# A change to a kernel

A Trainium2 kernel in raw Bass. Each change is traced through the code before it is run; then its result is given, and at the end why.

## The inputs

From the reference program:

~~~python
kernel_name = 'mk_adaln_d1_jaxref_r4_30b40e'
~~~

The reference program's inputs, by name, type and shape:

~~~text
L0_attn_x: float32 [2, 2048, 256]
L0_attn_qkv_w: float32 [768, 256]
L0_attn_out_proj_w: float32 [256, 256]
L0_attn_out_gate_w: float32 [256, 256]
L0_attn_out_gate_b: float32 [256]
L0_attn_decay_param: float32 [8]
L0_attn_conv_w: float32 [256, 1, 4]
L0_attn_conv_b: float32 [256]
L0_attn_pw_w: float32 [256, 256]
L0_attn_gate_w: float32 [256, 512]
L0_attn_w1: float32 [704, 256]
L0_attn_w2: float32 [704, 256]
L0_attn_w3: float32 [256, 704]
L0_attn_norm1_w: float32 [256]
L0_attn_norm2_w: float32 [256]
L0_ffn_router_w: float32 [256, 8]
L0_ffn_router_b: float32 [8]
L0_ffn_expert_w: float32 [8, 256, 256]
L0_ffn_expert_b: float32 [8, 256]
L0_c: float32 [2, 256]
L0_wmod: float32 [256, 1536]
~~~

## The kernel

This version passes the check below. Parts that the changes do not touch are left out, as marked.

~~~python
from contextlib import ExitStack
import concourse.bass as bass
from concourse import mybir
ALU = mybir.AluOpType
ACT = mybir.ActivationFunctionType
F32 = mybir.dt.float32
F32R = mybir.dt.float32r
P = 128
BATCH, SEQ, HID = 2, 2048, 256
KC = HID // P
HEADS, TAPS, INTER, EXPERTS = 8, 4, 704, 8
TILE = 512
BLK = TILE // P
# ... lines 14 to 16 left out
HALO = TAPS - 1
LN_EPS, RMS_EPS = 1e-5, 1e-6
W_QKV = 0
W_PW = W_QKV + KC * 3 * HID
W_GATE = W_PW + KC * HID
W_OUT = W_GATE + KC * HID
# ... lines 23 to 28 left out
C_N1, C_N2, C_CW, C_CB, C_GB, C_DEC, C_C, C_RW, C_RB = 0, 2, 4, 12, 14, 16, 18, 22, 38
C_COLS = 46
K_ID, K_HS, K_HX = 0, 128, 144
# ... lines 32 to 35 left out
K_COLS = K_TOK + BATCH * SEQ // P
# ... lines 37 to 41 left out
def count(n, per, k):
    return per * n + k
def reuse(eng, sem, value):
    if isinstance(value, int) and value <= 0:
        return
    eng.wait_ge(sem, value)
def build(nc, x, wall, wexp, wmod, params, consts, ebias, out, rec):
    with ExitStack() as ctx:
# ... lines 50 to 53 left out
        bank = [ctx.enter_context(nc.psum_tensor(f"bank{i}", [P, TILE], F32)) for i in range(8)]
        small = bank[3]
        w_hi, w_lo = sb("w_hi", [P, W_COLS], F32R), sb("w_lo", [P, W_COLS], F32R)
        par, con = sb("par", [P, C_COLS]), sb("con", [P, K_COLS])
        ident = con[:, K_ID:K_ID + P]
        head_sum = con[:, K_HS:K_HS + 16].rearrange("p (f h) -> p f h", f=KC)
        head_spread = con[0:32, K_HX:K_HX + 2 * P].rearrange("p (f m) -> p f m", f=KC)
# ... lines 61 to 65 left out
        esq = sb("esq", [P, KC, TILE])
        hn = sb("hn", [P, KC, HALO + TILE])
        halo = [sb(f"halo{p}", [P, KC, HALO]) for p in range(2)]
        a_hi, a_lo = sb("a_hi", [P, KC, TILE], F32R), sb("a_lo", [P, KC, TILE], F32R)
        s_hi, s_lo = sb("s_hi", [P, KC, TILE], F32R), sb("s_lo", [P, KC, TILE], F32R)
        l_hi, l_lo = sb("l_hi", [P, KC, TILE], F32R), sb("l_lo", [P, KC, TILE], F32R)
        t_hi, t_lo = sb("t_hi", [P, KC, TILE], F32R), sb("t_lo", [P, KC, TILE], F32R)
        n_hi, n_lo = sb("n_hi", [P, KC, TILE], F32R), sb("n_lo", [P, KC, TILE], F32R)
        p_hi, p_lo = sb("p_hi", [P, 2, TILE], F32R), sb("p_lo", [P, 2, TILE], F32R)
        cbuf = sb("cbuf", [P, KC, TILE])
        th = sb("th", [P, KC, TILE])
        qb, kb = sb("qb", [P, KC, TILE]), sb("kb", [P, KC, TILE])
        vb, kvb = sb("vb", [P, KC, TILE]), sb("kvb", [P, KC, TILE])
        x2 = sb("x2", [P, KC, TILE])
# ... lines 80 to 88 left out
        ve1, ve2 = sb("ve1", [P, BLK]), sb("ve2", [P, BLK])
        rs1, rs2 = sb("rs1", [P, BLK]), sb("rs2", [P, BLK])
        nm1, nm2 = sb("nm1", [P, BLK]), sb("nm2", [P, BLK])
        mse1, mse2 = sb("mse1", [P, BLK]), sb("mse2", [P, BLK])
        rms1, rms2 = sb("rms1", [P, BLK]), sb("rms2", [P, BLK])
# ... lines 94 to 97 left out
        recT = sb("recT", [32, TILE])
        dec = sb("dec", [P, KC])
        kss_c = [sb(f"kss_c{p}", [P, KC]) for p in range(2)]
        kvs_c = [sb(f"kvs_c{p}", [P, KC]) for p in range(2)]
        csil = sb("csil", [P, KC * BATCH])
        cth = sb("cth", [P, KC * BATCH])
        hgb = sb("hgb", [P, KC])
# ... lines 105 to 157 left out
        SP_ = 40
# ... lines 159 to 182 left out
        def is_first(n):
            return isinstance(n, int) and n == 0
# ... lines 185 to 196 left out
        def _(sp):
# ... lines 198 to 207 left out
            def step(n, j, p):
                if has(n + 1):
                    q, jq = (1, j) if p == 0 else (0, j + 1)
                    src = tile_of(sp, x_flat, HID, q, jq)
# ... lines 212 to 224 left out
        def _(pe):
            mm = pe.matmul
# ... lines 227 to 241 left out
            def product(out_, terms, done, start=True, stop=True):
                k, last_ = 0, None
                todo = [(wh, ah) for wh, wl, ah, al in terms] + [(wl, ah) for wh, wl, ah, al in terms] + [
                    (wh, al) for wh, wl, ah, al in terms]
                for k, (a, b) in enumerate(todo):
                    last_ = mm(out_, a, b, start=start and k == 0, stop=stop and k == len(todo) - 1)
                if done is not None:
                    last_.then_inc(done, 1)
                return last_
            def dense(out_, base, width, a, hi, lo, done):
                product(out_, [(w(w_hi, base, kc, width, a), w(w_lo, base, kc, width, a), hi[:, kc, :], lo[:, kc, :])
                               for kc in range(KC)], done)
            def rows_of(bk, col, done):
                for b in range(BLK):
                    last_ = mm(bk[:, b * P:(b + 1) * P], col[:, b:b + 1].to_broadcast([P, P]), ident, start=True, stop=True)
                last_.then_inc(done, 1)
            def sums(src, done):
                for b in range(BLK):
                    for f in range(KC):
                        last_ = mm(small[:, b:b + 1], src[:, f, b * P:(b + 1) * P], ones[:, 0:1],
                                   start=f == 0, stop=f == KC - 1)
# ... lines 263 to 281 stand in the diff
                def chunk(c):
                    if not back:
                        return
                    if c == 0:
                        pe.wait_ge(s["hn2_hi"], count(m, KC, KC))
                        pe.wait_ge(s["hn2_lo"], count(m, KC, KC))
                        reuse(pe, s["x1_ready"], count(m, 2, 0))
# ... lines 289 to 294 left out
                def w3(c):
# ... lines 296 to 301 left out
                    for f in range(KC):
                        product(bank[4 + f][:, :],
# ... lines 304 to 307 left out
                if front:
                    pe.wait_ge(s["hn_hi"], count(n, KC, KC))
# ... lines 310 to 337 stand in the diff
                        pe.wait_ge(s["hn2"], count(m, KC, KC))
                    for f in range(KC):
                        for b in range(BLK):
                            last_ = pe.transpose(bank[4 + f][:, b * P:(b + 1) * P], ht[:, b, f * P:(f + 1) * P], ident)
                        last_.then_inc(s["hT_ps"], 1)
# ... lines 343 to 351 stand in the diff
                    if back:
                        pe.wait_ge(s["ms2"], count(m, 1, 1))
                    for b in range(BLK):
                        for f in range(KC):
# ... lines 356 to 386 stand in the diff
                    for b in range(BLK):
                        last_ = pe.transpose(small[0:32, b * P:(b + 1) * P], rec_tok[:, 32 * b:32 * b + 32], ident)
                    last_.then_inc(s["recT_ps"], 1)
# ... lines 390 to 401 stand in the diff
                if front:
# ... lines 403 to 429 stand in the diff
                if back:
                    pe.wait_ge(s["y_ready"], count(m, KC, KC))
# ... lines 432 to 483 left out
        def _(act):
            A = act.activation
            act.wait_ge(s["par_in"], 16)
            A(cth[:, :], par[:, C_C:C_C + 4], ACT.Tanh, scale=0.5).then_inc(s["hc_th"], 1)
            A(dec[:, :], par[:, C_DEC:C_DEC + KC], ACT.Tanh, scale=0.5).then_inc(s["hc_th"], 1)
            def norm1(n, p):
                act.wait_ge(s["ln1_nm"], count(n, 1, 1))
                reuse(act, s["t_ps"], count(n, KC, 0))
                for b in range(BLK):
# ... lines 493 to 504 stand in the diff
                    act.wait_ge(s["h_ready"], count(n, KC, f + 1))
                    A(hn[:, f, HALO:], h[p][:, f, :], ACT.Square).then_inc(s["sq_ready"], 1)
# ... lines 507 to 512 stand in the diff
                  ACT.Copy).then_inc(s["w_hi_done"], 1)
            def round_hi(n, dst, src, ready, done):
                for f in range(KC):
                    act.wait_ge(ready, count(n, KC, f + 1))
                    A(dst[:, f, :], src[:, f, :], ACT.Copy).then_inc(done, 1)
            round_hi(0, a_hi, hn[:, :, HALO:], s["hn_ready"], s["hn_hi"])
            def step(n, j, p):
                m, m2 = n - 1, n - 2
                front, back, late, head = has(n), has(m), has_late(n), has(n + 1)
                q, jq = (1, j - 1) if p == 0 else (0, j)
                def gate(c):
                    if not back:
                        return
                    act.wait_ge(s["a_ps"], count(m, CHUNKS, c + 1))
                    reuse(act, s["gate_a"], count(m, CHUNKS, c - 1))
                    A(tha[:, c % 2, :], bank[6][:, :], ACT.Tanh, scale=0.5).then_inc(s["th_a"], 1)
                def split(c):
                    if not back:
                        return
                    act.wait_ge(s["prod"], count(m, CHUNKS, c + 1))
# ... lines 533 to 549 stand in the diff
                    act.wait_ge(s["x1_ready"], count(m2, 2, 2))
                    act.dma_start(dst[:, :, HID:2 * HID], x1[:, :, :]).then_inc(s["x1_stored"], 16)
                    for b in range(BLK):
# ... lines 553 to 603 stand in the diff
                        A(x2[:, f, :], x2[:, f, :], ACT.Copy, scale=mod[:, 4 + f, q:q + 1]).then_inc(s["x2g"], 1)
                gate(4)
                if front:
                    round_hi(n, t_hi, kvb, s["o_ready"], s["o_hi"])
                split(4)
                if back:
                    src = tile_of(act, x_flat, HID, q, jq)
                    if late:
# ... lines 612 to 629 stand in the diff
            for i in range(4):
                act.wait_ge(we_in[i], 16)
                A(w_hi[:, i * PIECE:(i + 1) * PIECE], stage[i][:, :, :].rearrange("p f t -> p (f t)"),
                  ACT.Copy).then_inc(s["we_hi_done"], 1)
            def body(t, i, r):
                act.wait_ge(s["tr_ps"], t + 1)
                reuse(act, s["y_e_ps"], t - RING + 1)
                A(hs_hi[r], bank[r][:, 0:HID], ACT.Copy).then_inc(s["th_hi"], 1)
            slots(act, body)
        @block.vector
        def _(dve):
            TT, TS, STT = dve.tensor_tensor, dve.tensor_scalar, dve.scalar_tensor_tensor
# ... lines 642 to 685 left out
                dve.tensor_copy(sbt[:, b, :], bank[b][:, 0:HID]).then_inc(s["prep"], 1)
# ... lines 687 to 695 left out
            STT(out=mod[:, 4:6, :], in0=mod[:, 4:6, :], scalar=-1.0, in1=mods[:, :, :], op0=ALU.add,
                op1=ALU.mult).then_inc(s["prep"], 1)
            STT(out=gbt[:, :, :], in0=gbt[:, :, :], scalar=-1.0, in1=gneg, op0=ALU.add, op1=ALU.mult).then_inc(s["mod_done"], 1)
            def rms1_in(n):
                dve.wait_ge(s["st1_ps"], count(n, 1, 1))
                TS(mse1[:, :], small[:, 0:BLK], 1.0 / HID, RMS_EPS, ALU.mult, ALU.add).then_inc(s["ms1"], 1)
            def norm_h(n, p):
                if is_first(n):
                    dve.wait_ge(s["prep"], 7)
# ... lines 705 to 711 stand in the diff
                dve.tensor_copy(halo[p][:, :, :], hn[:, :, TILE:TILE + HALO]).then_inc(s["halo_in"], 1)
            rms1_in(0)
            norm_h(0, 0)
            for i, (a, m) in enumerate(PIECES):
# ... lines 716 to 721 stand in the diff
                q = 1 - p
                def glu(c):
                    if not back:
                        return
                    dve.wait_ge(s["th_a"], count(m, CHUNKS, c + 1))
                    reuse(dve, s["p_lo_done"], count(m, CHUNKS, c - 1))
                    STT(out=gated[:, c % 2, :], in0=tha[:, c % 2, :], scalar=1.0, in1=bank[6][:, :], op0=ALU.add,
                        op1=ALU.mult).then_inc(s["gate_a"], 1)
                    dve.wait_ge(s["b_ps"], count(m, CHUNKS, c + 1))
# ... lines 731 to 740 stand in the diff
                        TS(esq[:, f, :], esq[:, f, :], 1.0, None, ALU.min).then_inc(em, 1)
                    for f in range(KC):
                        dve.wait_ge(em, count(n, KC, f + 1))
                        STT(out=dst[:, f, :], in0=bank[bk[f]][:, :], scalar=0.0, in1=esq[:, f, :], op0=ALU.max,
                            op1=ALU.add).then_inc(done, 1)
                def scan(buf, carry, done):
                    for f in range(KC):
                        dve.tensor_tensor_scan(buf[:, f, :], dec[:, f:f + 1].to_broadcast([P, TILE]), buf[:, f, :],
                                               carry[:, f:f + 1], ALU.mult, ALU.add).then_inc(done, 1)
                    for f in range(KC):
                        dve.wait_ge(done, count(n, KC, f + 1))
                        dve.tensor_copy(carry[:, f:f + 1], buf[:, f, TILE - 1:TILE]).then_inc(s["carry"], 1)
                def conv(taps):
                    for t in taps:
                        for f in range(KC):
                            tap = par[:, C_CW + f * TAPS + t:C_CW + f * TAPS + t + 1]
                            src = hn[:, f, t:t + TILE]
                            if t == 0:
                                last = TS(cbuf[:, f, :], src, tap, par[:, C_CB + f:C_CB + f + 1], ALU.mult, ALU.add)
                            else:
                                dve.wait_ge(s["conv"], count(n, KC * TAPS, KC * (t - 1) + f + 1))
                                last = STT(out=cbuf[:, f, :], in0=src, scalar=tap, in1=cbuf[:, f, :], op0=ALU.mult, op1=ALU.add)
                            last.then_inc(s["conv"], 1)
                if back:
                    for f in range(KC):
                        dve.wait_ge(s["thm"], count(m, KC, f + 1))
# ... lines 767 to 779 stand in the diff
                        dve.wait_ge(s["y_ps"], count(m2, 2, i + 1))
                        TT(x1[:, 2 * i:2 * i + 2, :], bank[6 + i][:, :].rearrange("p (b d) -> p b d", b=2),
                           x1[:, 2 * i:2 * i + 2, :], ALU.add).then_inc(s["x1_ready"], 1)
# ... lines 783 to 794 stand in the diff
                        stats1(n + 1, j, 1)
# ... lines 796 to 851 stand in the diff
                    low(n, t_lo, kvb, t_hi, s["o_hi"], s["o_lo"])
                glu(4)
                if front:
                    for f in range(KC):
                        dve.wait_ge(s["thg"], count(n, KC, f + 1))
# ... lines 857 to 877 stand in the diff
                k[0] += 1
                ins.then_inc(s["route"], 1)
# ... lines 880 to 882 left out
            best, esum, gate, best_rank, pos, slot_f, lane_f, gate_hi = (by_blk[:, i, :] for i in range(8))
            dve.wait_ge(s["lg"], TILES)
# ... lines 885 to 926 left out
            for g in range(NBLK // BLK):
# ... lines 928 to 935 left out
                for v, val in enumerate((tok, gate, None)):
                    dst = slot_oh_all[:, (g % 2) * BLK:(g % 2 + 1) * BLK, v * SP_:(v + 1) * SP_]
# ... lines 938 to 956 left out
            def low(t, i, r):
                dve.wait_ge(s["th_hi"], t + 1)
                reuse(dve, s["y_e_ps"], t - RING + 1)
                TT(hs_lo[r], bank[r][:, 0:HID], hs_hi[r].bitcast(F32), ALU.subtract).then_inc(s["th_lo"], 1)
# ... lines 961 to 985 left out
        def _(pool):
            TT = pool.tensor_tensor
            pool.memset(mhalf[:, :], -0.5).then_inc(s["mhalf_set"], 1)
            pool.wait_ge(s["mhalf_set"], 1)
            def rsqrt(n, dst, src, ready, done, per=1):
                pool.wait_ge(ready, count(n, per, per))
                TT(dst[:, :], src[:, :], mhalf[:, :], ALU.pow).then_inc(done, 1)
            def low(n, dst, src, hi, ready, done):
                for f in range(KC):
                    pool.wait_ge(ready, count(n, KC, f + 1))
# ... lines 996 to 1002 stand in the diff
                def split(c):
                    if not back:
                        return
# ... lines 1006 to 1018 stand in the diff
                    TT(ht[:, :, :], ht[:, :, :], sbt[:, p:p + 1, :].to_broadcast([P, BLK, HID]), ALU.add).then_inc(s["ht_add"], 1)
                if front:
                    if back:
                        pool.wait_ge(s["hn2_lo"], count(m, KC, KC))
                    for f in range(KC):
# ... lines 1024 to 1052 stand in the diff
                        pool.wait_ge(s["att"], count(n, KC, f + 1))
                        pool.wait_ge(s["loc_lo"], count(n, KC, KC))
                        TT(cbuf[:, f, :], cbuf[:, f, :], qb[:, f, :], ALU.subtract).then_inc(s["dmix"], 1)
                    pool.wait_ge(s["dmix"], count(n, KC, KC))
                    for f in range(KC):
                        pool.wait_ge(s["att_lo"], count(n, KC, f + 1))
                        TT(qb[:, f, :], qb[:, f, :], h[p][:, f, :], ALU.add).then_inc(s["hatt"], 1)
            pipeline(pool, step)
            h1 = rec
            for r in range(RING):
                pool.memset(rows_in[r], 0.0).then_inc(s["g_clear"], 1)
            pool.wait_ge(s["g_clear"], RING)
# ... lines 1065 to 1083 left out
def kernel(L0_attn_x, L0_attn_qkv_w, L0_attn_out_proj_w, L0_attn_out_gate_w, L0_attn_out_gate_b, L0_attn_decay_param,
# ... lines 1085 to 1101 left out
        rows(L0_attn_w1, (HID, INTER_PAD)), rows(L0_attn_w2, (HID, INTER_PAD)), rows(L0_attn_w3, (INTER_PAD, HID))], axis=1))
# ... lines 1103 to 1111 left out
        np.broadcast_to(np.asarray(L0_ffn_router_b), (P, EXPERTS))], axis=1))
# ... lines 1113 to 1115 left out
    for f in range(KC):
        for r in range(P):
            head = (f * P + r) // per_head
# ... lines 1119 to 1135 left out
~~~

## The check

Each version is built for the chip and then run in the instruction-level simulator with its race detector on. The run must end, and the outputs must be finite and agree with the reference within bounds. A version can fail by a data race, a semaphore race, a deadlock, NaN or inf, wrong values, a read of memory that it has not written, or a refusal by the build. The simulator fills memory that was never written with NaN and refuses most reads of bytes that still belong to an earlier tile.

## Change 1, to the kernel above

~~~diff
--- before.py
+++ after.py
@@ -263,19 +263,23 @@
                 last_.then_inc(done, 1)
             def head_t(n):
                 pe.wait_ge(s["xn_ready"], count(n, BLK, BLK))
-                for f, bk in ((0, 2), (1, 0)):
-                    reuse(pe, s["v_ready"] if f == 0 else s["loc"], count(n - 1, KC, KC if f == 0 else 1) if not is_first(n) else 0)
+                for f, bk in ((0, 0), (1, 2)):
+                    if not is_first(n):
+                        pe.wait_ge(s["loc" if f else "q_ready"], count(n - 1, KC, KC - f))
                     for b in range(BLK):
                         last_ = pe.transpose(bank[bk][:, b * P:(b + 1) * P], xn[:, b, f * P:(f + 1) * P], ident)
                     last_.then_inc(s["t_ps"], 1)
             def head_sums(n):
                 pe.wait_ge(s["sq_ready"], count(n, KC, KC))
+                if not is_first(n):
+                    pe.wait_ge(s["recT_ready"], count(n - 1, 1, 1))
                 sums(hn[:, :, HALO:], s["st1_ps"])
             def head_rows(n):
                 pe.wait_ge(s["rms1_ready"], count(n, 1, 1))
+                pe.wait_ge(s["h_ready"], count(n, KC, 1))
                 if not is_first(n):
-                    pe.wait_ge(s["loc"], count(n - 1, KC, KC))
-                rows_of(bank[1], rms1, s["r1_ps"])
+                    pe.wait_ge(s["o_ready"], count(n - 1, KC, KC))
+                rows_of(bank[0], rms1, s["r1_ps"])
             def step(n, j, p):
                 m, m2 = n - 1, n - 2
                 front, back, late, head = has(n), has(m), has_late(n), has(n + 1)
@@ -310,28 +314,34 @@
                     pe.wait_ge(s["hn_lo"], count(n, KC, KC))
                     if is_first(n):
                         pe.wait_ge(s["w_lo_done"], -(-W_PW // PIECE))
-                    dense(bank[0][:, :], W_QKV, 3 * HID, HID, a_hi, a_lo, s["k_ps"])
+                    else:
+                        pe.wait_ge(s["att_hi"], count(m, KC, 1))
+                    dense(bank[2][:, :], W_QKV, 3 * HID, HID, a_hi, a_lo, s["k_ps"])
                     reuse(pe, s["thm"], count(n, KC, -1))
                     dense(bank[1][:, :], W_QKV, 3 * HID, HID + P, a_hi, a_lo, s["k_ps"])
                     reuse(pe, s["thm"], count(n, KC, 0))
-                    dense(bank[2][:, :], W_QKV, 3 * HID, 0, a_hi, a_lo, s["q_ps"])
+                    dense(bank[0][:, :], W_QKV, 3 * HID, 2 * HID, a_hi, a_lo, s["v_ps"])
                 if back:
                     pe.wait_ge(s["sq2"], count(m, KC, KC))
-                    pe.wait_ge(s["recT_ready"], count(m, 1, 1))
+                    if front:
+                        pe.wait_ge(s["ms1"], count(n, 1, 1))
+                    else:
+                        pe.wait_ge(s["recT_ready"], count(m, 1, 1))
                     sums(kvb, s["st2_ps"])
                 if front:
                     pe.wait_ge(s["k_ready"], count(n, KC, 1))
-                    dense(bank[0][:, :], W_QKV, 3 * HID, P, a_hi, a_lo, s["q_ps"])
-                    pe.wait_ge(s["k_ready"], count(n, KC, 2))
-                    dense(bank[1][:, :], W_QKV, 3 * HID, 2 * HID, a_hi, a_lo, s["v_ps"])
+                    dense(bank[2][:, :], W_QKV, 3 * HID, 2 * HID + P, a_hi, a_lo, s["v_ps"])
                 if back:
                     pe.wait_ge(s["rms2_ready"], count(m, 1, 1))
                     reuse(pe, s["y_ready"], count(m, KC, 0))
                     rows_of(bank[4], rms2, s["r2_ps"])
                 if front:
-                    pe.wait_ge(s["q_ready"], count(n, KC, 1))
-                    dense(bank[2][:, :], W_QKV, 3 * HID, 2 * HID + P, a_hi, a_lo, s["v_ps"])
+                    pe.wait_ge(s["k_ready"], count(n, KC, 2))
+                    dense(bank[1][:, :], W_QKV, 3 * HID, 0, a_hi, a_lo, s["q_ps"])
+                    pe.wait_ge(s["v_ready"], count(n, KC, 1))
+                    dense(bank[0][:, :], W_QKV, 3 * HID, P, a_hi, a_lo, s["q_ps"])
                 chunk(0)
+                chunk(1)
                 if late:
                     pe.wait_ge(s["ht_add"], count(m2, 1, 1))
                     if back:
@@ -343,9 +353,9 @@
                 if front:
                     pe.wait_ge(s["s_hi_done"], count(n, KC, KC))
                     pe.wait_ge(s["s_lo_done"], count(n, KC, KC))
-                    pe.wait_ge(s["q_ready"], count(n, KC, 2))
-                    dense(bank[0][:, :], W_PW, HID, 0, s_hi, s_lo, s["l_ps"])
-                    pe.wait_ge(s["v_ready"], count(n, KC, 1))
+                    pe.wait_ge(s["v_ready"], count(n, KC, 2))
+                    dense(bank[2][:, :], W_PW, HID, 0, s_hi, s_lo, s["l_ps"])
+                    pe.wait_ge(s["q_ready"], count(n, KC, 1))
                     dense(bank[1][:, :], W_PW, HID, P, s_hi, s_lo, s["l_ps"])
                 if late:
                     pe.wait_ge(s["hT_ready"], count(m2, KC, KC))
@@ -356,31 +366,24 @@
                             last_ = mm(small[:, b * EXPERTS:(b + 1) * EXPERTS], hT[:, f, b * P:(b + 1) * P],
                                        par[:, C_RW + f * EXPERTS:C_RW + (f + 1) * EXPERTS], start=f == 0, stop=f == KC - 1)
                     last_.then_inc(s["lg_ps"], 1)
-                chunk(1)
-                if head:
-                    head_t(n + 1)
                 w3(0)
                 chunk(2)
                 if head:
+                    head_t(n + 1)
+                w3(1)
+                if front:
+                    pe.wait_ge(s["qk"], count(n, KC, KC))
                     if late:
                         pe.wait_ge(s["lg"], count(m2, 1, 1))
                     elif back:
                         pe.wait_ge(s["ms2"], count(m, 1, 1))
-                    head_sums(n + 1)
-                w3(1)
-                if front:
-                    pe.wait_ge(s["qk"], count(n, KC, KC))
-                    if head:
-                        pe.wait_ge(s["ms1"], count(n + 1, 1, 1))
-                    elif late:
-                        pe.wait_ge(s["lg"], count(m2, 1, 1))
+                    else:
+                        pe.wait_ge(s["ms1"], 1)
                     for b in range(BLK):
                         for f in range(KC):
                             last_ = mm(small[:, b * HEADS:(b + 1) * HEADS], kb[:, f, b * P:(b + 1) * P],
                                        head_sum[:, f, :], start=f == 0, stop=f == KC - 1)
                     last_.then_inc(s["den_ps"], 1)
-                if head:
-                    head_rows(n + 1)
                 chunk(3)
                 if front:
                     pe.wait_ge(s["den_rec"], count(n, 1, 1))
@@ -390,12 +393,12 @@
                 w3(2)
                 if front:
                     pe.wait_ge(s["recT_ready"], count(n, 1, 1))
+                    pe.wait_ge(s["loc"], count(n, KC, KC))
+                    mm(bank[1][:, :], head_spread[:, 0, :], recT[:, :], start=True, stop=True).then_inc(s["rec_ps"], 1)
                     if head:
-                        pe.wait_ge(s["h_ready"], count(n + 1, KC, KC))
+                        pe.wait_ge(s["h_ready"], count(n + 1, KC, 1))
                     else:
-                        pe.wait_ge(s["loc"], count(n, KC, KC))
-                        pe.wait_ge(s["v_ready"], count(n, KC, KC))
-                    mm(bank[2][:, :], head_spread[:, 0, :], recT[:, :], start=True, stop=True).then_inc(s["rec_ps"], 1)
+                        pe.wait_ge(s["q_ready"], count(n, KC, KC))
                     mm(bank[0][:, :], head_spread[:, 1, :], recT[:, :], start=True, stop=True).then_inc(s["rec_ps"], 1)
                 chunk(4)
                 w3(3)
@@ -403,27 +406,33 @@
                     pe.wait_ge(s["o_hi"], count(n, KC, KC))
                     pe.wait_ge(s["o_lo"], count(n, KC, KC))
                     if head:
-                        pe.wait_ge(s["hn_ready"], count(n + 1, KC, KC))
+                        pe.wait_ge(s["h_ready"], count(n + 1, KC, KC))
                     if is_first(n):
                         pe.wait_ge(s["w_lo_done"], len(PIECES))
-                    dense(bank[1][:, :], W_GATE, HID, 0, t_hi, t_lo, s["g_ps"])
-                    dense(bank[2][:, :], W_GATE, HID, P, t_hi, t_lo, s["g_ps"])
+                    dense(bank[2][:, :], W_GATE, HID, 0, t_hi, t_lo, s["g_ps"])
+                    dense(bank[1][:, :], W_GATE, HID, P, t_hi, t_lo, s["g_ps"])
                 chunk(5)
                 w3(4)
+                if head:
+                    head_sums(n + 1)
                 if front:
                     pe.wait_ge(s["o2_hi"], count(n, KC, KC))
                     pe.wait_ge(s["o2_lo"], count(n, KC, KC))
-                    dense(bank[0][:, :], W_OUT, HID, 0, s_hi, s_lo, s["o_ps"])
-                    pe.wait_ge(s["thg"], count(n, KC, 1))
+                    pe.wait_ge(s["thg"], count(n, KC, KC))
+                    dense(bank[2][:, :], W_OUT, HID, 0, s_hi, s_lo, s["o_ps"])
                     dense(bank[1][:, :], W_OUT, HID, P, s_hi, s_lo, s["o_ps"])
                 w3(5)
+                if head:
+                    head_rows(n + 1)
                 if front:
                     pe.wait_ge(s["loc_hi"], count(n, KC, KC))
                     pe.wait_ge(s["loc_lo"], count(n, KC, KC))
                     pe.wait_ge(s["att_hi"], count(n, KC, KC))
                     pe.wait_ge(s["att_lo"], count(n, KC, KC))
-                    for f in range(KC):
-                        product(bank[1 + f][:, :],
+                    for f, bk in ((0, 1), (1, 0)):
+                        if f == 1 and head:
+                            pe.wait_ge(s["hn_ready"], count(n + 1, KC, KC))
+                        product(bank[bk][:, :],
                                 [(w(w_hi, W_MIX, kc, HID, f * P), w(w_lo, W_MIX, kc, HID, f * P),
                                   (l_hi if kc < KC else t_hi)[:, kc % KC, :], (l_lo if kc < KC else t_lo)[:, kc % KC, :])
                                  for kc in range(2 * KC)], s["m_ps"])
@@ -493,12 +502,13 @@
                     A(xn[:, b, :], xln[p][:, b, :], ACT.Identity, scale=rs1[:, b:b + 1],
                       bias=nm1[:, b:b + 1]).then_inc(s["xn_ready"], 1)
             def head_h(n, p):
-                for f, bk in ((0, 2), (1, 0)):
+                for f, bk in ((0, 0), (1, 2)):
                     act.wait_ge(s["t_ps"], count(n, KC, f + 1))
                     if f == 0 and not (isinstance(n, int) and n < 2):
                         act.wait_ge(s["hatt"], count(n - 2, KC, KC))
                     A(h[p][:, f, :], bank[bk][:, :], ACT.Identity, scale=mod[:, 2 + f, p:p + 1],
                       bias=mod[:, f, p:p + 1]).then_inc(s["h_ready"], 1)
+            def head_sq(n, p):
                 reuse(act, s["conv"], count(n, KC * TAPS, 0))
                 reuse(act, s["halo_in"], count(n, 2, 0))
                 for f in range(KC):
@@ -507,6 +517,7 @@
             act.wait_ge(s["mod_done"], 1)
             norm1(0, 0)
             head_h(0, 0)
+            head_sq(0, 0)
             for i, (a, m) in enumerate(PIECES):
                 act.wait_ge(w_in[i % 4], 16 * (i // 4 + 1))
                 A(w_hi[:, a:a + m], stage[i % 4][:, :, :].rearrange("p f t -> p (f t)")[:, 0:m],
@@ -533,17 +544,25 @@
                     reuse(act, s["w3_used"], count(m, CHUNKS, c - 1))
                     A(p_hi[:, c % 2, :], gated[:, c % 2, :], ACT.Copy).then_inc(s["p_hi_done"], 1)
                 if back:
-                    for f in range(KC):
+                    for f, bk in ((0, 1), (1, 0)):
                         act.wait_ge(s["m_ps"], count(m, KC, f + 1))
-                        A(th[:, f, :], bank[1 + f][:, :], ACT.Tanh, scale=0.5).then_inc(s["thm"], 1)
-                    act.wait_ge(s["o2"], count(m, KC, KC))
+                        A(th[:, f, :], bank[bk][:, :], ACT.Tanh, scale=0.5).then_inc(s["thm"], 1)
+                    act.wait_ge(s["o2_lo"], count(m, KC, KC))
                     for f in range(KC):
                         act.wait_ge(s["x2_ready"], count(m, KC, f + 1))
                         A(kvb[:, f, :], x2[:, f, :], ACT.Square).then_inc(s["sq2"], 1)
                 if front:
-                    for f in range(KC):
+                    for f, bk in ((0, 2), (1, 1)):
                         act.wait_ge(s["k_ps"], count(n, KC, f + 1))
-                        A(esq[:, f, :], bank[f][:, :], ACT.Exp).then_inc(s["ek"], 1)
+                        A(esq[:, f, :], bank[bk][:, :], ACT.Exp).then_inc(s["ek"], 1)
+                    for f, bk in ((0, 0), (1, 2)):
+                        act.wait_ge(s["v_ps"], count(n, KC, f + 1))
+                        A(vb[:, f, :], bank[bk][:, :], ACT.Copy).then_inc(s["v_ready"], 1)
+                    act.wait_ge(s["k_ready"], count(n, KC, 2))
+                    act.wait_ge(s["q_ps"], count(n, KC, 1))
+                    A(esq[:, 0, :], bank[1][:, :], ACT.Exp).then_inc(s["eq"], 1)
+                if back:
+                    round_hi(m, n_hi, kvb, s["hn2"], s["hn2_hi"])
                 if late:
                     dst = tile_of(act, rec_flat, 2 * HID, p, j - 1)
                     act.wait_ge(s["ln2_nm"], count(m2, 1, 1))
@@ -553,51 +572,42 @@
                         A(ht[:, b, :], x1[:, b, :], ACT.Identity, scale=rs2[:, b:b + 1],
                           bias=nm2[:, b:b + 1]).then_inc(s["xn2"], 1)
                 if front:
-                    act.wait_ge(s["q_ps"], count(n, KC, 1))
-                    act.wait_ge(s["k_ready"], count(n, KC, 1))
-                    A(esq[:, 0, :], bank[2][:, :], ACT.Exp).then_inc(s["eq"], 1)
                     act.wait_ge(s["q_ps"], count(n, KC, 2))
-                    act.wait_ge(s["k_ready"], count(n, KC, 2))
                     A(esq[:, 1, :], bank[0][:, :], ACT.Exp).then_inc(s["eq"], 1)
-                    act.wait_ge(s["v_ps"], count(n, KC, 1))
-                    A(vb[:, 0, :], bank[1][:, :], ACT.Copy).then_inc(s["v_ready"], 1)
-                if back:
-                    round_hi(m, n_hi, kvb, s["hn2"], s["hn2_hi"])
+                gate(0)
                 if front:
                     for f in range(KC):
                         act.wait_ge(s["conv"], count(n, KC * TAPS, KC * (TAPS - 1) + f + 1))
                         A(th[:, f, :], cbuf[:, f, :], ACT.Tanh, scale=0.5).then_inc(s["ths"], 1)
-                    act.wait_ge(s["v_ps"], count(n, KC, 2))
-                    A(vb[:, 1, :], bank[2][:, :], ACT.Copy).then_inc(s["v_ready"], 1)
+                split(0)
+                if front:
                     round_hi(n, s_hi, cbuf, s["s_ready"], s["s_hi_done"])
-                gate(0)
+                gate(1)
                 if late:
                     for f in range(KC):
                         act.wait_ge(s["hT_ps"], count(m2, KC, f + 1))
                         A(hT[:, f, :], bank[4 + f][:, :], ACT.Copy).then_inc(s["hT_ready"], 1)
                     act.dma_start(dst[:, :, 0:HID], ht[:, :, :]).then_inc(s["h_stored"], 16)
+                split(1)
+                if front:
+                    for f, bk in ((0, 2), (1, 1)):
+                        act.wait_ge(s["l_ps"], count(n, KC, f + 1))
+                        A(cbuf[:, f, :], bank[bk][:, :], ACT.Copy, scale=0.5).then_inc(s["loc"], 1)
                 if head:
                     norm1(n + 1, 1 - p)
-                split(0)
-                if front:
-                    for f in range(KC):
-                        act.wait_ge(s["l_ps"], count(n, KC, f + 1))
-                        A(cbuf[:, f, :], bank[f][:, :], ACT.Copy, scale=0.5).then_inc(s["loc"], 1)
-                gate(1)
+                gate(2)
+                if front:
+                    round_hi(n, l_hi, cbuf, s["loc"], s["loc_hi"])
+                split(2)
                 if head:
                     head_h(n + 1, 1 - p)
-                split(1)
-                if front:
-                    round_hi(n, l_hi, cbuf, s["loc"], s["loc_hi"])
-                gate(2)
-                split(2)
                 gate(3)
                 if front:
                     act.wait_ge(s["recT_ps"], count(n, 1, 1))
                     A(recT[:, :], small[0:32, :], ACT.Copy).then_inc(s["recT_ready"], 1)
                 split(3)
                 if head:
-                    round_hi(n + 1, a_hi, hn[:, :, HALO:], s["hn_ready"], s["hn_hi"])
+                    head_sq(n + 1, 1 - p)
                 if back:
                     for f in range(KC):
                         act.wait_ge(s["hn2"], count(m, KC, f + 1))
@@ -612,18 +622,21 @@
                         act.wait_ge(s["x1_stored"], count(m2, 16, 16))
                         act.wait_ge(s["h_stored"], count(m2, 16, 16))
                     act.dma_start(x1[:, :, :], src).then_inc(s["xres_in"], 16)
+                if front:
+                    for f, bk in ((0, 2), (1, 1)):
+                        act.wait_ge(s["g_ps"], count(n, KC, f + 1))
+                        A(th[:, f, :], bank[bk][:, :], ACT.Tanh, scale=0.5, bias=hgb[:, f:f + 1]).then_inc(s["thg"], 1)
                 gate(5)
                 if front:
-                    for f in range(KC):
-                        act.wait_ge(s["g_ps"], count(n, KC, f + 1))
-                        A(th[:, f, :], bank[1 + f][:, :], ACT.Tanh, scale=0.5, bias=hgb[:, f:f + 1]).then_inc(s["thg"], 1)
+                    round_hi(n, s_hi, kvb, s["o2"], s["o2_hi"])
                 split(5)
                 if front:
-                    round_hi(n, s_hi, kvb, s["o2"], s["o2_hi"])
-                    for f in range(KC):
+                    for f, bk in ((0, 2), (1, 1)):
                         act.wait_ge(s["o_ps"], count(n, KC, f + 1))
-                        A(qb[:, f, :], bank[f][:, :], ACT.Copy).then_inc(s["att"], 1)
-                    round_hi(n, t_hi, qb, s["att"], s["att_hi"])
+                        A(qb[:, f, :], bank[bk][:, :], ACT.Copy).then_inc(s["att"], 1)
+                        A(t_hi[:, f, :], bank[bk][:, :], ACT.Copy).then_inc(s["att_hi"], 1)
+                if head:
+                    round_hi(n + 1, a_hi, hn[:, :, HALO:], s["hn_ready"], s["hn_hi"])
             pipeline(act, step)
             act.wait_ge(s["route"], 2)
             A(rt[1], rt[0], ACT.Exp).then_inc(s["route_exp"], 1)
@@ -705,7 +718,7 @@
                 dve.tensor_copy(hn[:, :, 0:HALO], halo[p][:, :, :]).then_inc(s["halo_in"], 1)
                 dve.wait_ge(s["r1_ps"], count(n, 1, 1))
                 for f in range(KC):
-                    STT(out=hn[:, f, HALO:], in0=h[p][:, f, :], scalar=par[:, C_N1 + f:C_N1 + f + 1], in1=bank[1][:, :],
+                    STT(out=hn[:, f, HALO:], in0=h[p][:, f, :], scalar=par[:, C_N1 + f:C_N1 + f + 1], in1=bank[0][:, :],
                         op0=ALU.mult, op1=ALU.mult).then_inc(s["hn_ready"], 1)
                 dve.wait_ge(s["hn_ready"], count(n, KC, KC))
                 dve.wait_ge(s["halo_in"], count(n, 2, 1))
@@ -716,6 +729,11 @@
                 dve.wait_ge(s["w_hi_done"], i + 1)
                 TT(w_lo[:, a:a + m], stage[i % 4][:, :, :].rearrange("p f t -> p (f t)")[:, 0:m],
                    w_hi[:, a:a + m].bitcast(F32), ALU.subtract).then_inc(s["w_lo_done"], 1)
+            def low(n, dst, src, hi, ready, done):
+                for f in range(KC):
+                    dve.wait_ge(ready, count(n, KC, f + 1))
+                    TT(dst[:, f, :], src[:, f, :], hi[:, f, :].bitcast(F32), ALU.subtract).then_inc(done, 1)
+            low(0, a_lo, hn[:, :, HALO:], a_hi, s["hn_hi"], s["hn_lo"])
             def step(n, j, p):
                 m, m2 = n - 1, n - 2
                 front, back, late, head = has(n), has(m), has_late(n), has(n + 1)
@@ -731,10 +749,6 @@
                     dve.wait_ge(s["gate_a"], count(m, CHUNKS, c + 1))
                     STT(out=gated[:, c % 2, :], in0=gated[:, c % 2, :], scalar=0.5, in1=bank[7][:, :], op0=ALU.mult,
                         op1=ALU.mult).then_inc(s["prod"], 1)
-                def low(n, dst, src, hi, ready, done):
-                    for f in range(KC):
-                        dve.wait_ge(ready, count(n, KC, f + 1))
-                        TT(dst[:, f, :], src[:, f, :], hi[:, f, :].bitcast(F32), ALU.subtract).then_inc(done, 1)
                 def elu1(bk, dst, e, em, done):
                     for f in range(KC):
                         dve.wait_ge(e, count(n, KC, f + 1))
@@ -767,13 +781,17 @@
                         dve.wait_ge(s["dmix"], count(m, KC, f + 1))
                         STT(out=cbuf[:, f, :], in0=th[:, f, :], scalar=1.0, in1=cbuf[:, f, :], op0=ALU.add,
                             op1=ALU.mult).then_inc(s["umix"], 1)
-                    for f in range(KC):
                         dve.wait_ge(s["umix"], count(m, KC, f + 1))
                         dve.wait_ge(s["hatt"], count(m, KC, f + 1))
                         if f == 0:
                             reuse(dve, s["y_ps"], count(m, 2, 0))
                         STT(out=x2[:, f, :], in0=cbuf[:, f, :], scalar=0.5, in1=qb[:, f, :], op0=ALU.mult,
                             op1=ALU.add).then_inc(s["x2_ready"], 1)
+                if front:
+                    elu1((2, 1), kb, s["ek"], s["ekm"], s["k_ready"])
+                if back:
+                    dve.wait_ge(s["st2_ps"], count(m, 1, 1))
+                    TS(mse2[:, :], small[:, 0:BLK], 1.0 / HID, RMS_EPS, ALU.mult, ALU.add).then_inc(s["ms2"], 1)
                 if late:
                     dve.wait_ge(s["xres_in"], count(m2, 16, 16))
                     for i in range(2):
@@ -783,12 +801,35 @@
                     dve.wait_ge(s["x1_ready"], count(m2, 2, 2))
                     stats(m2, x1, bn2, sm2, dm2, ve2, s["ln2_bn"], s["ln2_ve"])
                 if front:
-                    elu1((0, 1), kb, s["ek"], s["ekm"], s["k_ready"])
-                if back:
-                    dve.wait_ge(s["st2_ps"], count(m, 1, 1))
-                    TS(mse2[:, :], small[:, 0:BLK], 1.0 / HID, RMS_EPS, ALU.mult, ALU.add).then_inc(s["ms2"], 1)
+                    if back:
+                        dve.wait_ge(s["x2_ready"], count(m, KC, KC))
+                    conv((0,))
                 if late:
                     neg_mean(m2, sm2, rs2, nm2, s["ln2_rstd"], s["ln2_nm"])
+                if front:
+                    conv((1,))
+                if back:
+                    dve.wait_ge(s["r2_ps"], count(m, 1, 1))
+                    for f in range(KC):
+                        STT(out=kvb[:, f, :], in0=x2[:, f, :], scalar=par[:, C_N2 + f:C_N2 + f + 1], in1=bank[4][:, :],
+                            op0=ALU.mult, op1=ALU.mult).then_inc(s["hn2"], 1)
+                    low(m, n_lo, kvb, n_hi, s["hn2_hi"], s["hn2_lo"])
+                if front:
+                    conv((2, 3))
+                glu(0)
+                if front:
+                    for f in range(KC):
+                        dve.wait_ge(s["ths"], count(n, KC, f + 1))
+                        STT(out=cbuf[:, f, :], in0=th[:, f, :], scalar=1.0, in1=cbuf[:, f, :], op0=ALU.add,
+                            op1=ALU.mult).then_inc(s["s_ready"], 1)
+                    low(n, s_lo, cbuf, s_hi, s["s_hi_done"], s["s_lo_done"])
+                    elu1((1, 0), qb, s["eq"], s["eqm"], s["q_ready"])
+                glu(1)
+                if front:
+                    dve.wait_ge(s["kv_ready"], count(n, KC, KC))
+                    if is_first(n):
+                        dve.wait_ge(s["prep"], 9)
+                    scan(kb, kss_c[p], s["kss"])
                 if head:
                     dve.wait_ge(s["xn_ready"], count(n, BLK, BLK))
                     if p == 0:
@@ -796,56 +837,25 @@
                     else:
                         stats1(n + 1, j + 1, 0)
                 if front:
-                    if back:
-                        dve.wait_ge(s["x2_ready"], count(m, KC, KC))
-                    conv((0, 1))
-                if back:
-                    dve.wait_ge(s["r2_ps"], count(m, 1, 1))
-                    for f in range(KC):
-                        STT(out=kvb[:, f, :], in0=x2[:, f, :], scalar=par[:, C_N2 + f:C_N2 + f + 1], in1=bank[4][:, :],
-                            op0=ALU.mult, op1=ALU.mult).then_inc(s["hn2"], 1)
-                if front:
-                    conv((2, 3))
-                if back:
-                    low(m, n_lo, kvb, n_hi, s["hn2_hi"], s["hn2_lo"])
-                if front:
-                    for f in range(KC):
-                        dve.wait_ge(s["ths"], count(n, KC, f + 1))
-                        STT(out=cbuf[:, f, :], in0=th[:, f, :], scalar=1.0, in1=cbuf[:, f, :], op0=ALU.add,
-                            op1=ALU.mult).then_inc(s["s_ready"], 1)
-                    elu1((2, 0), qb, s["eq"], s["eqm"], s["q_ready"])
-                    low(n, s_lo, cbuf, s_hi, s["s_hi_done"], s["s_lo_done"])
+                    scan(kvb, kvs_c[p], s["kvs"])
                 if head:
                     neg_mean(n + 1, sm1, rs1, nm1, s["ln1_rstd"], s["ln1_nm"])
-                if front:
-                    dve.wait_ge(s["kv_ready"], count(n, KC, KC))
-                    if is_first(n):
-                        dve.wait_ge(s["prep"], 9)
-                    scan(kb, kss_c[p], s["kss"])
-                glu(0)
-                if front:
-                    scan(kvb, kvs_c[p], s["kvs"])
                 if late:
                     dve.wait_ge(s["lg_ps"], count(m2, 1, 1))
                     dst = logits[:, p, bass.ds((j - 1) * BLK, BLK), :]
                     TT(dst, small[:, 0:BLK * EXPERTS].rearrange("p (b e) -> p b e", e=EXPERTS),
                        par[:, C_RB:C_RB + EXPERTS].rearrange("p (o e) -> p o e", o=1).to_broadcast([P, BLK, EXPERTS]),
                        ALU.add).then_inc(s["lg"], 1)
-                glu(1)
                 glu(2)
-                if head:
-                    rms1_in(n + 1)
                 if front:
                     dve.wait_ge(s["den_ps"], count(n, 1, 1))
                     TS(den[:, :, :], small[:, 0:BLK * HEADS].rearrange("p (b h) -> p b h", h=HEADS), 1e-6, None,
                        ALU.max).then_inc(s["den_max"], 1)
                     dve.wait_ge(s["den_max"], count(n, 1, 1))
                     dve.reciprocal(rec_diag, den[:, :, :]).then_inc(s["den_rec"], 1)
-                if head:
-                    norm_h(n + 1, 1 - p)
                 glu(3)
                 if front:
-                    for f, bk in ((0, 2), (1, 0)):
+                    for f, bk in ((0, 1), (1, 0)):
                         dve.wait_ge(s["qv"], count(n, KC, f + 1))
                         dve.wait_ge(s["rec_ps"], count(n, KC, f + 1))
                         TT(kvb[:, f, :], kvb[:, f, :], bank[bk][:, :], ALU.mult).then_inc(s["o_ready"], 1)
@@ -857,21 +867,25 @@
                         dve.wait_ge(s["dgate"], count(n, KC, f + 1))
                         STT(out=th[:, f, :], in0=th[:, f, :], scalar=1.0, in1=kvb[:, f, :], op0=ALU.add,
                             op1=ALU.mult).then_inc(s["ugate"], 1)
-                    for f in range(KC):
                         dve.wait_ge(s["ugate"], count(n, KC, f + 1))
                         STT(out=kvb[:, f, :], in0=th[:, f, :], scalar=0.5, in1=vb[:, f, :], op0=ALU.mult,
                             op1=ALU.add).then_inc(s["o2"], 1)
+                    low(n, s_lo, kvb, s_hi, s["o2_hi"], s["o2_lo"])
                 glu(5)
-                if front:
-                    low(n, s_lo, kvb, s_hi, s["o2_hi"], s["o2_lo"])
+                if head:
+                    rms1_in(n + 1)
+                if front:
+                    low(n, t_lo, qb, t_hi, s["att_hi"], s["att_lo"])
+                if head:
+                    norm_h(n + 1, 1 - p)
                 if back:
                     dve.wait_ge(s["w3_used"], count(m, CHUNKS, CHUNKS))
                     for f in range(KC):
                         dve.wait_ge(s["x2g"], count(m, KC, f + 1))
                         STT(out=x2[:, f, :], in0=bank[4 + f][:, :], scalar=mod[:, 4 + f, q:q + 1], in1=x2[:, f, :],
                             op0=ALU.mult, op1=ALU.add).then_inc(s["y_ready"], 1)
-                if front:
-                    low(n, t_lo, qb, t_hi, s["att_hi"], s["att_lo"])
+                if head:
+                    low(n + 1, a_lo, hn[:, :, HALO:], a_hi, s["hn_hi"], s["hn_lo"])
             pipeline(dve, step)
             k = [0]
             def routed(ins):
@@ -996,7 +1010,6 @@
                     TT(dst[:, f, :], src[:, f, :], hi[:, f, :].bitcast(F32), ALU.subtract).then_inc(done, 1)
             rsqrt(0, rs1, ve1, s["ln1_ve"], s["ln1_rstd"], 6)
             rsqrt(0, rms1, mse1, s["ms1"], s["rms1_ready"])
-            low(0, a_lo, hn[:, :, HALO:], a_hi, s["hn_hi"], s["hn_lo"])
             def step(n, j, p):
                 m, m2 = n - 1, n - 2
                 front, back, late, head = has(n), has(m), has_late(n), has(n + 1)
@@ -1006,13 +1019,10 @@
                     pool.wait_ge(s["p_hi_done"], count(m, CHUNKS, c + 1))
                     TT(p_lo[:, c % 2, :], gated[:, c % 2, :], p_hi[:, c % 2, :].bitcast(F32),
                        ALU.subtract).then_inc(s["p_lo_done"], 1)
+                if back:
+                    rsqrt(m, rms2, mse2, s["ms2"], s["rms2_ready"])
                 if late:
                     rsqrt(m2, rs2, ve2, s["ln2_ve"], s["ln2_rstd"], 6)
-                if back:
-                    rsqrt(m, rms2, mse2, s["ms2"], s["rms2_ready"])
-                if head:
-                    rsqrt(n + 1, rs1, ve1, s["ln1_ve"], s["ln1_rstd"], 6)
-                if late:
                     pool.wait_ge(s["xn2"], count(m2, BLK, BLK))
                     TT(ht[:, :, :], ht[:, :, :], cbt[:, p:p + 1, :].to_broadcast([P, BLK, HID]), ALU.mult).then_inc(s["ht_mul"], 1)
                     pool.wait_ge(s["ht_mul"], count(m2, 1, 1))
@@ -1024,29 +1034,29 @@
                         pool.wait_ge(s["v_ready"], count(n, KC, f + 1))
                         pool.wait_ge(s["k_ready"], count(n, KC, f + 1))
                         TT(kvb[:, f, :], kb[:, f, :], vb[:, f, :], ALU.mult).then_inc(s["kv_ready"], 1)
+                split(0)
+                split(1)
+                if head:
+                    rsqrt(n + 1, rs1, ve1, s["ln1_ve"], s["ln1_rstd"], 6)
+                if front:
                     pool.wait_ge(s["carry"], count(n, 2 * KC, KC))
                     for f in range(KC):
                         pool.wait_ge(s["q_ready"], count(n, KC, f + 1))
                         TT(kb[:, f, :], kb[:, f, :], qb[:, f, :], ALU.mult).then_inc(s["qk"], 1)
-                split(0)
-                if front:
                     pool.wait_ge(s["carry"], count(n, 2 * KC, 2 * KC))
                     for f in range(KC):
                         TT(kvb[:, f, :], kvb[:, f, :], qb[:, f, :], ALU.mult).then_inc(s["qv"], 1)
-                split(1)
-                if head:
-                    rsqrt(n + 1, rms1, mse1, s["ms1"], s["rms1_ready"])
                 split(2)
                 if front:
                     low(n, l_lo, cbuf, l_hi, s["loc_hi"], s["loc_lo"])
                 split(3)
-                if head:
-                    low(n + 1, a_lo, hn[:, :, HALO:], a_hi, s["hn_hi"], s["hn_lo"])
                 if front:
                     for f in range(KC):
                         pool.wait_ge(s["o_lo"], count(n, KC, f + 1))
                         TT(kvb[:, f, :], kvb[:, f, :], vb[:, f, :], ALU.subtract).then_inc(s["dgate"], 1)
                 split(4)
+                if head:
+                    rsqrt(n + 1, rms1, mse1, s["ms1"], s["rms1_ready"])
                 split(5)
                 if front:
                     for f in range(KC):
~~~

### Trace

1. Hunks in order.
- PE `head_t`: banks 0, 2, with waits on `q_ready`/`loc`. `head_sums` adds `recT_ready`. `head_rows` moves to bank 0, with waits on `h_ready` and `o_ready`.
- PE step: k goes to banks 2, 1; v to 0, 2; q to 1, 0; l to 2, 1; rec to 1, 0; g to 2, 1; o to 2, 1; m to 1, 0. The `small` users (bank 3) are re-ordered: st2, lg, den, recT, st1.
- ACT: `head_sq` is split from `head_h`, v copies move early, and `t_hi` is written straight from PSUM.
- DVE: `low` for `a_lo` moves in from Pool; conv, scan, glu, `rms1_in` and `norm_h` are re-ordered.
- Pool: loses `low` for `a_lo`; the rsqrt calls are re-ordered.

2. Bank 0 over a middle trip n. Sequence: `head_rows(n)` in trip n-1, mix f=1 of m, v f=0 of n, q f=1, `head_t(n+1)` f=0, rec f=1, then `head_rows(n+1)`.
- Mix f=1 overwrites r1 after `hn_ready` of n+1 reaches KC. Closed.
- v f=0 waits `reuse(pe, s["thm"], count(n, KC, 0))` = 2n, all thm through n-1, so the ACT read of bank 0 is over.
- q f=1 waits `v_ready` count 1, the ACT copy of bank 0.
- `head_t(n+1)` f=0 waits `q_ready` count(n, KC, 2). `elu1((1, 0), ...)` reads bank 0 for f=1 in its second STT, and ACT's Exp of bank 0 precedes it through `eq`. Closed.
- rec f=1 waits `h_ready` count(n+1, KC, 1), ACT's read of bank 0.
- `head_rows(n+1)` waits `o_ready` count(n, KC, KC), the DVE multiply by bank 0. Closed by that line.

3. Bank 1: k f=1, q f=0, l f=1, rec f=0, g f=1, o f=1, mix f=0.
- k f=1 waits `thm` count(n, KC, -1) = 2n-1, the first thm of m, which now reads bank 1. Closed.
- q f=0 waits `k_ready` 2, the `elu1` read of bank 1.
- l f=1 waits `q_ready` 1, rec f=0 waits `loc` KC.
- g f=1 comes after `o_hi`, which follows `o_ready` for both f. o f=1 waits `thg` KC.
- Mix f=0 must follow ACT's reads of bank 1 for o f=1. ACT reads it twice, `A(qb...)` then `A(t_hi...)`. PE waits `att_hi` KC, the later read. Closed.

4. Bank 2: k f=0, v f=1, l f=0, `head_t` f=1, g f=0, o f=0.
- k f=0 of n waits `att_hi` count(m, KC, 1), ACT's last read of o f=0. In trip 0 bank 2 holds `head_t(0)` f=1; PE waits `hn_hi`, which follows `h_ready`. Closed.
- v f=1 waits `k_ready` 1; l f=0 waits `v_ready` 2; `head_t` f=1 waits `s["loc" if f else "q_ready"]` count(n, KC, KC-1), so loc 1, the copy of bank 2.
- g f=0 waits `h_ready` KC of n+1. Closed.

5. `small`, PE order per trip: st2(m), lg(m2), den(n), recT(n), st1(n+1).
- st2 waits `ms1` count(n), the read of st1(n), when front; otherwise `recT_ready`.
- lg waits `ms2` of m. den waits `lg` of m2, `ms2` or `ms1`; `ms1` at 1 covers trip 0.
- In the first drain trip there is no front, and lg follows ms2. The last trip with late but no back: lg writes after DVE's read of the previous lg, which DVE issues before `neg_mean` of m2; `ln2_nm`, `xn2`, `ht_add` and `hT_ready` follow that, and PE waits `hT_ready`. Closed.
- recT waits `den_rec`, after den's read by the `den_max` TS. st1(n+1) waits `recT_ready` n. Closed.

6. `xn` and other head buffers. `norm1(n+1)` waits `t_ps` count(n+1, KC, 0), the earlier transposes. `head_sq` writes `hn[:, f, HALO:]`; prior readers are conv(n) (`conv` waited), halo copy (`halo_in` count(n+1, 2, 0) = all), ACT's own `hn_hi`, and the `low` into `a_lo`. That last one now runs on DVE at the end of trip n-1, before conv(n) on the same in-order queue, and conv's final increment is waited. Strict FIFO on VectorE gives issue order; the conv tap ops complete after it. Closed.

7. Does `hn` hold squares while `norm_h` reads it? `head_sums` on PE reads squares, `st1_ps` → ms1 → `rms1_ready` → r1 → `r1_ps`, and `norm_h` waits `r1_ps`. Closed. `esq` for n+1 is untouched by it.

8. `esq` in trip n: ek f → TS min → STT reading it sets `k_ready`. ACT's eq f=0 waits `k_ready` 2; eq f=1 follows. For the next trip, ek f=0 of n+1 waits `k_ps`, and PE reached k through `hn_lo` and `att_hi`; `q_ready` was waited before `head_t`. Closed.

9. `kvb`. `sq2` of m squares x2 into `kvb` after `o2_lo`; the `ugate`/`o2` chain precedes. Readers: `dgate`, `low(s_lo)` (o2_lo), ACT's `o2_hi`, which that `low` waits. st2's sums read it; `hn2` overwrites after `r2_ps`, downstream of st2. `n_lo` and `n_hi` read it; Pool's kv write waits `hn2_lo` KC. ACT's later Copy loop over `hn2` works on x2, not `kvb`. Closed.

10. `s_hi`/`s_lo`. `round_hi(n, s_hi, cbuf)` in trip n overwrites o2's s_hi of m, read by PE's o dense. `s_ready` follows `ths`, conv, and `x2_ready` of m, which follows `umix` and `thm`, so `m_ps`, issued after o on the in-order PE. Closed. In the same trip `round_hi(n, s_hi, kvb)` must follow PW: `o2` follows `thg`, `g_ps`, PE after l. Closed.

11. `t_hi`. `A(t_hi[:, f, :], bank[bk]...)` overwrites the gate operand. It waits `o_ps` f+1; o dense is issued after both g denses, and matmuls complete in order. Output F32R from PSUM by ACT, legal. `low(n, t_lo, qb, t_hi, ...)` waits `att_hi` only. It reads `qb`, written by `A(qb...)` just before on ACT. Does `att_hi` order that write? It is an earlier instruction on the same ACT queue with its own increment `att`, and DVE never waits `att`. 
- The Trainium skill says ScalarE's queue is strict FIFO and that engine-attached increments fire on completion. The `att_hi` of f belongs to a later ACT instruction than the `qb` write of f, so `pe`'s and `dve`'s waits cover it. Pool's `dmix` still waits `att`, and `hatt` rewrites `qb` after `att_lo`. This closes by the queue order.

12. `cbuf`, `vb`, `th`, `qb`. `conv((0,))` waits `x2_ready` KC, so umix is done with `cbuf`. ACT's loc copy writes `cbuf` after `l_ps`, behind `s_lo_done`. The earlier v copies write `vb` in trip n, whose last reader is o2 of m. ACT waits `o2_lo` count(m, KC, KC) before sq2; that follows o2 on DVE. `ths` writes `th` after conv, behind umix. `thg` follows `g_ps`, behind `o_lo`, hence behind `s_ready`. All close.

13. Can the first half of the step lock up?
- PE: k, v0, st2 (needs sq2), v1 (needs `k_ready`), r2 (`rms2_ready`), q0, q1, chunk 0.
- ACT: thm, sq2, ek, v, eq0, n_hi. DVE: x2, elu k, ms2, x1, conv 0, neg_mean2, conv 1, hn2, n_lo, conv 2-3, glu 0. Pool: rms2, rs2.
- chunk 0 needs `hn2_lo`: DVE needs `hn2_hi`, ACT needs `hn2` and q0, and q0 is issued earlier. chunk 1, now directly behind chunk 0, needs gate 0 and glu 0. ACT reaches gate 0 after xn2 and q1; DVE after conv. Neither needs later PE work. Closed.

14. Middle.
- ACT: ths, split 0, s_hi, gate 1, hT, split 1, loc, norm1, gate 2. DVE: s, s_lo, elu q, glu 1, scan kb, stats1, scan kvb, neg_mean1, lg, glu 2, den.
- norm1 needs `ln1_rstd`; Pool gives it after split 1, which ACT feeds before loc. `head_t(n+1)` sits after chunk 2 on PE and needs norm1, which ACT runs before gate 2. den needs qk, from Pool once `carry` and `q_ready` arrive, and `lg`, before glu 2. No cycle.

15. End, with chunk values 3 to 5.
- ACT recT needs chunk 3 and recT from PE. rec f=1 needs `h_ready`, and head_h precedes gate 3. `o_hi` follows gate 4, and chunk 4 follows rec.
- g → thg → gate 5 → o2_hi → split 5; chunk 5 is issued after g. DVE's `s_lo` needs only `o2_hi`, then glu 5.
- Pool waits `ms1` of n+1 before split 5. `rms1_in` runs after glu 5 and needs `st1_ps`; PE issues `head_sums` before o and w3(5), needing only `sq_ready` and recT. So Pool reaches split 5, w3(5) runs, `head_rows` follows, `norm_h` gets `r1_ps`, and mix f=1 gets `hn_ready`. No cycle.

16. Chunk slots: glu(c) waits `p_lo_done` c-1 and split(c) waits `w3_used` c-1. split 2 needs w3(0), split 4 needs w3(2), split 5 needs w3(3); each is issued earlier on PE. Closed.

17. Prologue: `low(0, a_lo, ...)` moves to DVE after the PIECES loop, and `hn_hi` comes after ACT's PIECES loop, whose slots DVE has freed. `hn_lo` now has DVE as its only incrementer among the printed lines; the same holds for `v_ready` on ACT. The declarations and the SP step's waits are left out.

18. Weighing: every moved bank has a wait naming its last reader, and the queues show no cycle. The riskiest new access is `head_rows` writing bank 0 inside the trip that used it for rec. It is closed by `pe.wait_ge(s["o_ready"], count(n - 1, KC, KC))`, with `hn_ready` guarding the mix after it. The forecast is a pass, with residual risk in the unprinted waits.

Verdict before the run: it passes the check (chance of passing: 80 in 100).

### Result

The version passed the check.

## Why change 1 passed

A near version failed with a data race:

~~~text
PsumBankConflict: PSUM bank conflict (core 0): DVE READ(bank2) and the earlier Activation READ(bank2) both use PSUM bank 2, partitions 0-31, and nothing orders them: the earlier instruction is Activation instruction #52 and engine DVE is only synchronized with Activation instructions through #51.
Prior Instruction I-2817 : ACT Activation out=[dt.float32@qb_set:[[1024, 128], [1, 512]]] in=[dt.float32@bank2_set:[[512, 128], [1, 512]], 0, 1, 0] func=ActivationFunctionType.Copy  update:S[att]++1
[cut]
~~~

From that version to this one:

~~~diff
--- before.py
+++ after.py
@@ -316,5 +316,5 @@
                         pe.wait_ge(s["w_lo_done"], -(-W_PW // PIECE))
                     else:
-                        pe.wait_ge(s["att"], count(m, KC, 1))
+                        pe.wait_ge(s["att_hi"], count(m, KC, 1))
                     dense(bank[2][:, :], W_QKV, 3 * HID, HID, a_hi, a_lo, s["k_ps"])
                     reuse(pe, s["thm"], count(n, KC, -1))
@@ -430,5 +430,4 @@
                     pe.wait_ge(s["att_hi"], count(n, KC, KC))
                     pe.wait_ge(s["att_lo"], count(n, KC, KC))
-                    pe.wait_ge(s["att"], count(n, KC, KC))
                     for f, bk in ((0, 1), (1, 0)):
                         if f == 1 and head:
@@ -635,6 +634,6 @@
                     for f, bk in ((0, 2), (1, 1)):
                         act.wait_ge(s["o_ps"], count(n, KC, f + 1))
+                        A(qb[:, f, :], bank[bk][:, :], ACT.Copy).then_inc(s["att"], 1)
                         A(t_hi[:, f, :], bank[bk][:, :], ACT.Copy).then_inc(s["att_hi"], 1)
-                        A(qb[:, f, :], bank[bk][:, :], ACT.Copy).then_inc(s["att"], 1)
                 if head:
                     round_hi(n + 1, a_hi, hn[:, :, HALO:], s["hn_ready"], s["hn_hi"])
@@ -877,7 +876,5 @@
                     rms1_in(n + 1)
                 if front:
-                    for f, bk in ((0, 2), (1, 1)):
-                        dve.wait_ge(s["att_hi"], count(n, KC, f + 1))
-                        TT(t_lo[:, f, :], bank[bk][:, :], t_hi[:, f, :].bitcast(F32), ALU.subtract).then_inc(s["att_lo"], 1)
+                    low(n, t_lo, qb, t_hi, s["att_hi"], s["att_lo"])
                 if head:
                     norm_h(n + 1, 1 - p)
@@ -1069,4 +1066,5 @@
                     pool.wait_ge(s["dmix"], count(n, KC, KC))
                     for f in range(KC):
+                        pool.wait_ge(s["att_lo"], count(n, KC, f + 1))
                         TT(qb[:, f, :], qb[:, f, :], h[p][:, f, :], ALU.add).then_inc(s["hatt"], 1)
             pipeline(pool, step)
~~~

The tightest place is the end of a trip, where ACT reads each output-projection bank (2, then 1) twice, for `qb` and for `t_hi`, and DVE forms `t_lo` beside it.

In the near version ACT copied `t_hi` first and `qb` second. DVE waited only on `att_hi` and then read `bank[bk]` itself. That wait covered the first copy, not the second. The message names the pair: a DVE read of bank 2, and Activation #52, a Copy into `qb` that updates `att`. #51 is likely the `t_hi` copy.

The rule is in the message and in the Trainium skill's PSUM page: two engines in one bank and quadrant collide, reads against reads included.

Here `low(n, t_lo, qb, t_hi, s["att_hi"], s["att_lo"])` reads SBUF, so DVE no longer touches those banks at that point. ACT writes `qb` before `t_hi`, so `att_hi`, raised by the later instruction of a strict FIFO engine, also covers the `qb` write. Since DVE now reads `qb`, Pool's `pool.wait_ge(s["att_lo"], count(n, KC, f + 1))` holds back the add that overwrites it. No single hunk was run alone.

On a chip. No chip run of this version is shown, and a pass in the simulator leaves that open.

The trace in hindsight. The forecast was right. Step 11 decided it: "`att_hi` of f belongs to a later ACT instruction than the `qb` write of f"; step 3 applied the same fact to bank 1 ("the later read") and step 4 to bank 2.

Recounted: `thm` thresholds 2n and 2n-1, `loc` 1 before bank 2 is reused, and `w3_used` 1, 3 and 4 for splits 2, 4 and 5 all agree with the code.

Steps 13 and 16 lean on left-out lines of `chunk` and `w3`, step 17 on left-out declarations and SP waits; the pass settles those for the simulated run. Step 18 named bank 0 in `head_rows` as riskiest, while the near failure was in bank 2.

To carry over. When one engine reads a PSUM bank twice and another engine is released by a semaphore, check that the increment sits on the later read or on a later compute instruction of that engine, or that the second engine reads an SBUF copy instead; unordered reads of one bank and quadrant by two engines conflict too.
